# A change to a kernel

A Trainium2 kernel in raw Bass. Each change is traced through the code before it is run; then its result is given, and at the end why.

## The inputs

The reference program's inputs, by name, type and shape:

~~~text
x: float32 [8, 512, 256]
ctx_1024: float32 [8, 64, 256]
condB_tau: float32 [8]
fside_BxS2_0: float32 [8, 64]
condB_pt: float32 [8]
_lenS2: int32 [8]
L0_xcond_Wq: float32 [256, 256]
L0_xcond_bq: float32 [256]
L0_xcond_Wk: float32 [256, 256]
L0_xcond_bk: float32 [256]
L0_xcond_Wv: float32 [256, 256]
L0_xcond_bv: float32 [256]
L0_xcond_Wo: float32 [256, 256]
L0_xcond_bo: float32 [256]
L0_ffn_gate_w: float32 [256, 8]
L0_ffn_w1: float32 [8, 256, 512]
L0_ffn_b1: float32 [8, 512]
L0_ffn_ln1_g: float32 [8, 512]
L0_ffn_ln1_b: float32 [8, 512]
L0_ffn_w2: float32 [8, 512, 256]
L0_ffn_b2: float32 [8, 256]
L0_ffn_ln_g: float32 [256]
L0_ffn_ln_b: float32 [256]
L1_xcond_Wq: float32 [256, 256]
L1_xcond_bq: float32 [256]
L1_xcond_Wk: float32 [256, 256]
L1_xcond_bk: float32 [256]
L1_xcond_Wv: float32 [256, 256]
L1_xcond_bv: float32 [256]
L1_xcond_Wo: float32 [256, 256]
L1_xcond_bo: float32 [256]
L1_ffn_W1: float32 [256, 1024]
L1_ffn_b1: float32 [1024]
L1_ffn_quantum_phases: float32 [1024]
L1_ffn_quantum_weights_real: float32 [1024]
L1_ffn_quantum_weights_imag: float32 [1024]
L1_ffn_W2: float32 [1024, 256]
L1_ffn_b2: float32 [256]
L2_xcond_W_a: float32 [256, 256]
L2_xcond_W_c: float32 [256, 512]
L2_ffn_router_w: float32 [8, 256]
L2_ffn_w1: float32 [8, 1024, 256]
L2_ffn_b1: float32 [8, 1024]
L2_ffn_w2: float32 [8, 256, 1024]
L2_ffn_b2: float32 [8, 256]
L3_xcond_Wq: float32 [256, 256]
L3_xcond_bq: float32 [256]
L3_xcond_Wk: float32 [256, 256]
L3_xcond_bk: float32 [256]
L3_xcond_Wv: float32 [256, 256]
L3_xcond_bv: float32 [256]
L3_xcond_Wo: float32 [256, 256]
L3_xcond_bo: float32 [256]
L3_ffn_w_gate: float32 [1024, 256]
L3_ffn_w_up: float32 [1024, 256]
L3_ffn_w_down: float32 [256, 1024]
~~~

## The kernel

This version passes the check below. Parts that the changes do not touch are left out, as marked.

~~~python
from contextlib import ExitStack
import numpy as np
import concourse.bass as bass
from concourse import mybir
F32 = mybir.dt.float32
BF16 = mybir.dt.bfloat16
I32 = mybir.dt.int32
U32 = mybir.dt.uint32
ALU = mybir.AluOpType
ACT = mybir.ActivationFunctionType
AX = mybir.AxisListType
P = 128
NB, SEQ, D = 8, 512, 256
TPB = SEQ // P
NT = NB * TPB
DC = D // P
S = 64
# ... lines 18 to 24 left out
E, TOPK = 8, 2
F0, F1, F2, F3 = 512, 1024, 1024, 1024
NTILES = TOPK * NT + E - 1
EPS = 1e-5
MAGIC = 1.5 * 2.0 ** 23
TWO_PI = 2.0 * np.pi
WINDOW, DEV_POW = 16.0, 128.0
C_ID, C_TRI, C_ONE = 0, P, 2 * P
# ... lines 33 to 35 left out
C_P = C_L + S
C_E = C_P + 1
C_J = C_E + E
C_PART = C_J + NTILES
# ... lines 40 to 46 stand in the diff
    c[:, C_ID:C_ID + P] = np.eye(P)
    c[:, C_TRI:C_TRI + P] = p[:, None] < p[None, :]
    c[:, C_ONE:C_ONE + P] = 1.0
# ... lines 50 to 53 left out
    c[:, C_E:C_E + E] = E - np.arange(E)
    c[:, C_J:C_J + NTILES] = np.arange(NTILES)
    c[:, C_PART] = p
# ... lines 57 to 62 stand in the diff
        eng.wait_ge(sem, value)
def over_batches(eng, step, count=NB):
    step(0, 0, True, False)
    with eng.Fori(0, (count - 2) // 2) as i:
        step(i * 2 + 1, 1, False, False)
        step(i * 2 + 2, 0, False, False)
    step(count - 1, 1, False, True)
# ... lines 70 to 78 left out
class Core:
    def __init__(self, nc, ctx, a):
        self.nc, self.a = nc, a
        self.stale = []
        sem = lambda n: ctx.enter_context(nc.semaphore(n))
        self.zeroed, self.const_in = sem("zeroed"), sem("const_in")
# ... lines 85 to 88 left out
        sb = lambda n, s, d=F32: ctx.enter_context(nc.sbuf_tensor(n, s, d))
        self.x = sb("x_res", [P, NT * D])
        self.cst = sb("cst", [P, C_N])
# ... lines 92 to 102 left out
        self.x_in, self.small_in = [sem(f"x_in{b}") for b in range(NB)], sem("small_in")
        self.zs = nc.dram_tensor("rows_in", [(1 + NT) * P, D], F32, kind="Internal").ap()
# ... lines 105 to 111 stand in the diff
        self.arriving, self.loading = None, True
        self.f1_in, self.win_in, self.f3_in = sem("f1_in"), sem("win_in"), sem("f3_in")
# ... lines 114 to 119 stand in the diff
    ctx = ExitStack()
    sb = lambda n, s, d=F32: ctx.enter_context(nc.sbuf_tensor(n, s, d))
    def ps(name, shape, dtype=F32):
        size = int(np.prod(shape[1:]))
        words = size // (2 if dtype == BF16 else 1)
        at, taken[0] = taken[0], taken[0] + -(-words // BANK)
        assert taken[0] <= 8, name
        ap = k.psum[:, at * BANK:at * BANK + words]
        if dtype == BF16:
            ap = ap.bitcast(BF16)
        return ap if len(shape) == 2 else ap.rearrange("p (a b) -> p a b", a=shape[1])
    def sem(name):
        handle = ctx.enter_context(nc.semaphore(name))
        k.stale.append(handle)
        return handle
    return ctx, sb, ps, sem
# ... lines 136 to 147 left out
def load_stage(nc, k):
    ctx, sb, ps, sem = scoped(k)
    a = k.a
    with ctx:
        zero_set, ones_set = sem("ld_zero_set"), sem("ld_ones")
        with nc.Block() as block:
# ... lines 154 to 158 left out
            def _(act):
                act.dma_start(k.cst[:, :], a["cst"]).then_inc(k.small_in, 16)
# ... lines 161 to 174 left out
class Norm:
    def __init__(self, k, sem, name, shift=None):
        self.k, self.shift = k, shift
# ... lines 178 to 180 left out
    def statistics(self, dve, n, at=None):
        at = self.k.xt(n) if at is None else at
# ... lines 183 to 191 left out
    def root(self, pool, b):
        k, tiles = self.k, bass.ds(b * TPB, TPB)
# ... lines 194 to 203 left out
class LoopNorm(Norm):
    def moments(self, dve, b):
        k, ch = self.k, self.chain
        tiles = bass.ds(b * TPB, TPB)
# ... lines 208 to 221 left out
        k, tiles = self.k, bass.ds(b * TPB, TPB)
# ... lines 223 to 251 left out
        act.activation(got, got, ACT.Copy, scale=k.wt[0][:, n:n + 1]).then_inc(self.scaled, 1)
# ... lines 253 to 269 left out
def load_attention(eng, k, L, names="qkvo"):
    for c in names:
        eng.dma_start(k.att_w[c][:, :, :], k.a[f"L{L}_xcond_W{c}"]).then_inc(k.att_in, 16)
    for c in names:
        t, src = k.att_b["qkvo".index(c)], k.a[f"L{L}_xcond_b{c}"]
        eng.dma_start(t[:, :], src if c in "qk" else src.partition_broadcast(P)).then_inc(k.att_in, 16)
def attention(nc, k, L):
    ctx, sb, ps, sem = scoped(k)
    a = k.a
    nm = f"a{L}_"
    W = DC * GW
    SLOTS = HPC // 2
    with ctx:
# ... lines 283 to 286 left out
        shift = sb(nm + "shift", [P, NT])
        zT = sb(nm + "zT", [P, DC, SEQ])
# ... lines 289 to 292 left out
        of = sb(nm + "of", [P, 2, DK])
# ... lines 294 to 308 left out
        z_done, xb_done = sem(nm + "z_done"), sem(nm + "xb_done")
# ... lines 310 to 317 left out
        normed = NormedArrival(k, sb, sem, nm + "ar_", shift) if k.arriving == 0 else None
        k.arriving = None
        coming = arrival or normed
        in_norm = coming.norm if coming else Norm(k, sem, nm + "in", shift) if loading else None
        centred = in_norm.centred if in_norm else sem(nm + "centred")
        router = RouterFront(k, sb, sem, nm + "r_", L, 2) if L == 0 else None
        late_ps, late_copied = sem(nm + "late_ps"), sem(nm + "late_copied")
        out_norm = Norm(k, sem, nm + "out", k.shift if router else None)
# ... lines 326 to 329 left out
        if loading:
            rest = sb(nm + "rest", [P, NB * S])
# ... lines 332 to 334 left out
        with nc.Block() as block:
# ... lines 336 to 354 left out
            def _(pool):
# ... lines 356 to 359 left out
                for j in range(2):
                    pool.memset(of[j * S:(j + 1) * S, j, :], 1.0).then_inc(va_init, 1)
# ... lines 362 to 367 stand in the diff
                    pool.tensor_tensor(xs, xs, bo[:, None, :].to_broadcast([P, TPB, D]), ALU.add).then_inc(xb_done, 1)
# ... lines 369 to 386 left out
                for b in range(NB):
# ... lines 388 to 401 left out
                            normed.gain(pool, b + 3)
                    if in_norm and b + 2 < NB:
# ... lines 404 to 409 stand in the diff
                        for t in range(2, TPB):
                            arrival.add_first(pool, (b + 3) * TPB + t)
                    if not coming and b + 1 < NB:
                        add_bias(b + 1)
                    if router:
                        if b == 0:
                            pool.wait_ge(router.post_in, 16)
                        if b > 2:
                            router.add_post(pool, b - 3)
# ... lines 419 to 424 left out
            def _(pe):
                def turn(b, c):
                    if c == 0:
                        pe.wait_ge(z_done, b + 1)
# ... lines 429 to 470 left out
                def values(b, s, u):
# ... lines 472 to 474 left out
                    for c in range(DC):
                        for bank, own in ((val_b, True), (sum_b, False)):
                            for i in range(SLOTS):
                                slot = i // 2 * SLOTS + c * 2 + i % 2
# ... lines 479 to 666 left out
            def _(dve):
# ... lines 668 to 720 left out
                    def then(n, op):
                        op.then_inc(split, 1)
                        dve.wait_ge(split, n)
# ... lines 724 to 735 left out
                def step(b, s):
                    more = b + 1 < NB
                    for t in range(TPB):
# ... lines 739 to 760 left out
                        if normed:
                            if t == (0 if b else 1) and b + 3 < NB:
                                normed.sum_statistics(dve, b + 3)
                            if t == 2 and b + 2 < NB:
# ... lines 765 to 770 stand in the diff
                            for i in (0, 1):
# ... lines 772 to 831 left out
                if router:
                    take_logits(AHEAD - 1)
def dispatch(nc, k, L):
    ctx, sb, ps, sem = scoped(k)
    nm = f"r{L}_"
# ... lines 837 to 845 stand in the diff
            words = -(-width // (2 if dtype == BF16 else 1))
            at, taken[0] = taken[0], taken[0] + words
            assert taken[0] <= 3 * DC * SEQ
            part = work[:, at:at + words]
# ... lines 850 to 861 stand in the diff
        top = [sb(f"{nm}top{j}", [P, NT]) for j in range(TOPK)]
        gap, den = sb(nm + "gap", [P, NT]), sb(nm + "den", [P, NT])
        rank, turn_of, tile_of = (sb(nm + n, [P, TOPK * NT]) for n in ("rank", "turn", "tile"))
        cnt = [sb(f"{nm}cnt{j}", [P, E]) for j in range(3)]
# ... lines 866 to 886 stand in the diff
                sp.dma_start(k.zs[P + AHEAD * SEQ:P + NB * SEQ, :].rearrange("(t p) d -> p t d", p=P),
                             z.rearrange("p (t d) -> p t d", t=TPB)).then_inc(stored, 16)
                sp.wait_ge(selected, 2)
                load_expert_constants(sp, k, L)
                sp.wait_ge(stored, 16)
                sp.wait_ge(k.zeroed, 16)
# ... lines 893 to 915 stand in the diff
                    pe.wait_ge(lo_done, c + 1)
                    pe.wait_ge(slot_done, c + 1)
                    for i in range(NJ):
                        mm = pe.matmul(idb[:, 0:2 * NTILES], at_slot[s][:, i, :],
# ... lines 920 to 925 stand in the diff
                    act.wait_ge(zT_ps, t + 1)
                    act.activation(zT[:, :, t * P:(t + 1) * P], bank[t][:, 0:D].rearrange("p (c q) -> p c q", c=DC),
                                   ACT.Copy).then_inc(zT_copied, 1)
                for t in range(TPB):
                    n = EARLY + t
                    act.activation(z[:, t * D:(t + 1) * D], k.xt(n), ACT.Identity, bias=k.shift[:, n:n + 1],
                                   scale=k.rstd[:, n:n + 1]).then_inc(z_done, 1)
# ... lines 933 to 959 stand in the diff
                count = [0]
                def then(op):
# ... lines 962 to 969 stand in the diff
                        then(dve.tensor_reduce(largest, src, AX.X, ALU.max))
                        then(dve.tensor_tensor(found, src, bc(largest[:, :, None]), ALU.is_equal))
                        then(dve.tensor_tensor(found, found, bc(k.cst[:, None, C_E:C_E + E]), ALU.mult))
                        then(dve.tensor_reduce(code[:, tiles], found, AX.X, ALU.max))
                        then(dve.tensor_tensor(mine, found, bc(code[:, tiles, None]), ALU.is_equal))
                        if j == 0:
                            then(dve.scalar_tensor_tensor(rest[:, tiles, :], mine, -3e38, src, ALU.mult, ALU.add))
                            dve.sem_inc(selected, 1)
# ... lines 978 to 1000 stand in the diff
                then(dve.tensor_scalar(den[:, :], k.wt[1][:, :], 1.0, None, ALU.add))
                then(dve.reciprocal(k.wt[0][:, :], den[:, :]))
                then(dve.tensor_tensor(k.wt[1][:, :], k.wt[1][:, :], k.wt[0][:, :], ALU.mult))
                dve.wait_ge(place_ps, 1)
# ... lines 1005 to 1011 stand in the diff
                then(dve.tensor_scalar(turn_of[:, :], turn_of[:, :], MAGIC, None, ALU.add))
                then(dve.tensor_scalar(turn_of[:, :], turn_of[:, :], MAGIC, None, ALU.subtract))
                then(dve.scalar_tensor_tensor(slot16[:, :], turn_of[:, :], -float(P), rank[:, :], ALU.mult, ALU.add))
                then(dve.tensor_scalar(tiles[:, :], tiles[:, :], P - 1.0, 1.0 / P, ALU.add, ALU.mult))
                then(dve.tensor_scalar(tiles[:, :], tiles[:, :], -(0.5 - 0.5 / P), MAGIC, ALU.add, ALU.add))
                then(dve.tensor_scalar(tiles[:, :], tiles[:, :], MAGIC, None, ALU.subtract))
                src = tiles
                for sh, dst in ((1, cnt[1]), (2, cnt[2]), (4, cnt[1])):
                    dve.tensor_copy(dst[:, 0:sh], src[:, 0:sh]).then_inc(v, 1)
                    count[0] += 1
                    then(dve.tensor_tensor(dst[:, sh:E], src[:, sh:E], src[:, 0:E - sh], ALU.add))
                    src = dst
                end, start = cnt[1], cnt[2]
                then(dve.tensor_tensor(start[:, :], end[:, :], tiles[:, :], ALU.subtract))
                then(dve.tensor_tensor(each(prod), each(hot), start[:, None, :].to_broadcast([P, TOPK * NT, E]), ALU.mult))
                then(dve.tensor_reduce(tile_of[:, :], each(prod), AX.X, ALU.add))
                then(dve.tensor_tensor(tile16[:, :], tile_of[:, :], turn_of[:, :], ALU.add))
                for c in range(CHUNKS):
                    s, own = c % 2, slice(c * NJ, (c + 1) * NJ)
                    wait_pos(dve, ids_ps, c - 1)
                    dve.tensor_tensor(at_tile[s][:, :, :], tiles16[:, None, :].to_broadcast([P, NJ, NTILES]),
# ... lines 1033 to 1043 stand in the diff
                then(dve.tensor_scalar(over[:, :], row[:, :], float(P + NT * P), -float(NT * P), ALU.is_ge, ALU.mult))
                then(dve.tensor_tensor(k.src[:, :], row[:, :], over[:, :], ALU.add))
# ... lines 1046 to 1052 stand in the diff
    step(1, 1, True, lambda d: True)
    with eng.Fori(1, loop) as i:
        step(i * 2, 0, False, lambda d: True)
        step(i * 2 + 1, 1, False, lambda d: True)
    for j in range(2 * loop, NTILES):
        step(j, j % 2, False, lambda d, j=j: j + d < NTILES)
# ... lines 1059 to 1066 left out
def experts(nc, k, L):
    ctx, sb, ps, sem = scoped(k)
    a = k.a
    nm = f"e{L}_"
# ... lines 1071 to 1074 left out
    with ctx:
# ... lines 1076 to 1092 left out
        y_b = ps(nm + "py", [P, 512])
        x_in, y_out = k.row_in, k.row_out
        past = [16 * k.mixtures * ((NTILES + 1 - s) // 2) for s in range(2)]
# ... lines 1096 to 1236 left out
def experts_gelu(nc, k):
    ctx, sb, ps, sem = scoped(k)
    a = k.a
    nm = "e2_"
    F, FC = F2, F2 // P
    N1 = DC * F
    with ctx:
# ... lines 1244 to 1253 left out
        past = [16 * k.mixtures * ((NTILES + 1 - s) // 2) for s in range(2)]
        xT_ps, xT_copied, w_copied, h_ps, gelu_done, y_ps, y_done = (
            sem(nm + c) for c in ("xT_ps", "xT_copied", "w_copied", "h_ps", "gelu_done", "y_ps", "y_done"))
        owner = lambda eng, j: eng.value_load(k.owner[0:1, bass.ds(j, 1)], min_val=0, max_val=E - 1)
        with nc.Block() as block:
# ... lines 1259 to 1323 left out
            def _(dve):
# ... lines 1325 to 1329 left out
                def step(j, s, first, more):
# ... lines 1331 to 1334 left out
                    if not first:
                        wait_pos(dve, y_out[s], j * 8 + (past[s] - (8 if s else 0)))
# ... lines 1337 to 1343 left out
            def _(pool):
                for j in range(3):
                    fetch_rows(pool, k, j, xin, xT_ps)
                for j in range(NTILES):
                    if j + 3 < NTILES:
# ... lines 1349 to 1366 stand in the diff
        sp.wait_ge(self.z_done, TPB * (r + 1))
        sp.dma_start(self.k.zs[P + r * SEQ:P + (r + 1) * SEQ, :].rearrange("(t p) d -> p t d", p=P),
                     self.z[r % 2][:, :, :]).then_inc(self.stored[r % 2], 16)
    def all_stored(self, sp):
        for s in range(2):
            sp.wait_ge(self.stored[s], 16 * ((AHEAD + 1 - s) // 2))
    def normalise(self, act, m, centred):
        k, r, t = self.k, m // TPB, m % TPB
        if t == 0:
            act.wait_ge(centred, r + 1)
            if r > 1:
                act.wait_ge(self.copied, TPB * (r - 1))
                act.wait_ge(self.stored[r % 2], 16 * (r // 2))
        act.activation(self.z[r % 2][:, t, :], k.xt(m), ACT.Identity, bias=k.shift[:, m:m + 1],
                       scale=k.rstd[:, m:m + 1]).then_inc(self.z_done, 1)
    def turn(self, pe, m, dst):
        pe.wait_ge(self.z_done, m + 1)
        for c in range(DC):
            mm = pe.transpose(dst[:, c * P:(c + 1) * P], self.z[m // TPB % 2][:, m % TPB, c * P:(c + 1) * P], self.k.ident)
        return mm
    def logits(self, pe, r, dst, copied=None):
        pe.wait_ge(self.gate_in, 16)
# ... lines 1389 to 1408 stand in the diff
        self.k = k
# ... lines 1410 to 1420 stand in the diff
        eng.wait_ge(self.rows_in[b % R], 48 * (b // R) + 48)
    def fetch(self, sp, b):
        wait_pos(sp, self.x_done, b - R + 1)
        at = P + b * SEQ
        src = self.k.zs[at:at + SEQ, :].rearrange("(t p) d -> p t d", p=P)
        sp.dma_start(self.u[b % R], src).then_inc(self.rows_in[b % R], 16)
        for j in range(TOPK):
# ... lines 1428 to 1433 stand in the diff
            for t in range(TPB):
                n, at = b * TPB + t, self.u[b % R][:, t, :]
# ... lines 1436 to 1438 left out
                dve.scalar_tensor_tensor(at, self.y[j][b % R][:, t, :], self.k.wt[j][:, n:n + 1], at,
                                         ALU.mult, ALU.add).then_inc(done, 1)
    def scale(self, act, j, b):
        self.landed(act, b)
        for t in range(TPB):
            n, at = b * TPB + t, self.y[j][b % R][:, t, :]
            o = act.activation(at, at, ACT.Copy, scale=self.k.wt[j][:, n:n + 1])
        o.then_inc(self.scaled, 1)
    def sum(self, pool, b):
        u = self.u[b % R]
        for j, done in enumerate((self.part, self.summed)):
# ... lines 1450 to 1452 left out
            pool.tensor_tensor(u, u, self.y[j][b % R], ALU.add).then_inc(done, TPB)
# ... lines 1454 to 1458 left out
    def normalise_sum(self, act, b):
        act.wait_ge(self.u_norm.centred, b + 1)
        for t in range(TPB):
            n, at = b * TPB + t, self.u[b % R][:, t, :]
            o = act.activation(at, at, ACT.Identity, bias=self.u_shift[:, n:n + 1], scale=self.k.rstd[:, n:n + 1])
        o.then_inc(self.u_done, 1)
    def gain(self, eng, b):
        u = self.u[b % R]
# ... lines 1467 to 1473 stand in the diff
    def statistics(self, dve, b):
        dve.wait_ge(self.x_done, b + 1)
# ... lines 1476 to 1478 left out
def expert_rows(k, j, b):
    at = P + (j * NT + b * TPB) * P
    return k.ys[at:at + SEQ, :].rearrange("(t p) d -> p t d", p=P)
def load_expert_constants(eng, k, L):
    for t, (name, spread) in zip(k.expert_constants, (("b2", True), ("bt", False), ("b1", True), ("gt", False)
                                                      )[:4 if L == 0 else 2]):
        src = k.a[f"L{L}_ffn_{name}"]
        eng.dma_start(t[:, :], src.partition_broadcast(P) if spread else src).then_inc(k.const_in, 16)
        k.consts += 16
def mixture(nc, k, L):
    ctx, sb, ps, sem = scoped(k)
# ... lines 1490 to 1492 left out
        k.owner = sb(f"x{L}_owner", [1, NTILES], I32)
# ... lines 1494 to 1502 left out
def load_quantum(eng, k):
    for t, src in zip(k.f1, ("L1_ffn_W1", "L1_ffn_W2", "L1_ffn_par")):
        eng.dma_start(t[:, :, :], k.a[src]).then_inc(k.f1_in, 16)
    eng.dma_start(k.f1[3][:, :], k.a["L1_ffn_b2"].partition_broadcast(P)).then_inc(k.f1_in, 16)
def load_window(eng, k):
    wa, wc, pt, ln = k.win
    for t, src in ((wa, "L2_Wa"), (wc, "L2_Wc")):
        eng.dma_start(t[:, :, :], k.a[src]).then_inc(k.win_in, 16)
    for t, src in ((pt, "pt"), (ln, "len")):
        eng.dma_start(t[:, :], k.a[src].partition_broadcast(P)).then_inc(k.win_in, 16)
# ... lines 1513 to 1515 left out
def quantum_ffn(nc, k):
    ctx, sb, ps, sem = scoped(k)
    nm = "f1_"
# ... lines 1519 to 1521 left out
    with ctx:
# ... lines 1523 to 1525 left out
        zT = [sb(f"{nm}zT{s}", [P, DC, SEQ]) for s in range(2)]
# ... lines 1527 to 1534 left out
        z_done, b_done, zT_ps, zT_copied, h_ps, u_done, near_done, frac, sine, mixed, q_done, y_ps, x_added = (
            sem(nm + n) for n in ("z", "b", "zT_ps", "zT_copied", "h_ps", "u", "near", "frac", "sine",
                                  "mixed", "q", "y_ps", "x"))
        with nc.Block() as block:
# ... lines 1539 to 1542 left out
            def _(pool):
                pool.wait_ge(w_in, 64)
                def bias(b):
                    pool.wait_ge(z_done, b + 1)
                    xs = k.x[:, bass.ds(b * (TPB * D), TPB * D)].rearrange("p (t d) -> p t d", t=TPB)
# ... lines 1548 to 1569 left out
                def then(op):
                    n[0] += 1
                    op.then_inc(v, 1)
                    dve.wait_ge(v, n[0])
# ... lines 1574 to 1728 left out
def window_attention(nc, k):
    ctx, sb, ps, sem = scoped(k)
    nm = "a2_"
    a = k.a
    with ctx:
        wa, wc, pt, ln = k.win
        lo, hi, lf = sb(nm + "lo", [P, NB]), sb(nm + "hi", [P, NB]), sb(nm + "lf", [P, NB])
# ... lines 1736 to 1739 left out
        zT = [sb(f"{nm}zT{s}", [P, DC, SEQ]) for s in range(2)]
# ... lines 1741 to 1750 left out
        router, r_ps = RouterFront(k, sb, sem, nm + "r_", 2, 1), sem(nm + "r_ps")
# ... lines 1752 to 1759 left out
        with nc.Block() as block:
# ... lines 1761 to 1777 left out
            def _(dve):
                n = [0]
                def then(op):
                    n[0] += 1
                    op.then_inc(v, 1)
                    dve.wait_ge(v, n[0])
# ... lines 1784 to 1808 left out
                def softmax(b, s, between):
                    p = pr[s][:, :, :]
                    at = lambda t: t[:, bass.ds(b, 1), :].to_broadcast([P, TPB, S])
# ... lines 1812 to 1816 left out
                    dve.tensor_tensor(p, p, at(neg), ALU.add).then_inc(s_masked, 1)
                    dve.wait_ge(s_masked, b + 1)
                    dve.tensor_reduce(mx[:, :], p, AX.X, ALU.max).then_inc(s_max, 1)
                    dve.wait_ge(s_max, b + 1)
                    dve.tensor_tensor(p, p, bt(mx), ALU.subtract).then_inc(s_sub, 1)
                    between()
                    dve.wait_ge(e_done, b + 1)
                    dve.tensor_reduce(sm[:, :], p, AX.X, ALU.add).then_inc(s_sum, 1)
# ... lines 1825 to 1828 left out
                def residual(b, s):
                    dve.wait_ge(t_done, (b + 1) * TPB)
                    xs = k.x[:, bass.ds(b * (TPB * D), TPB * D)].rearrange("p (t d) -> p t d", t=TPB)
                    dve.tensor_tensor(xs, th[s][:, :, :], xs, ALU.add).then_inc(x_added, 1)
# ... lines 1833 to 1837 left out
                def step(b, s, after):
# ... lines 1839 to 1841 left out
                    if after(2):
# ... lines 1843 to 1848 stand in the diff
                for b in range(NB):
                    step(b, b % 2, lambda d, b=b: b + d < NB)
                residual(NB - 1, 1)
# ... lines 1852 to 1857 stand in the diff
            def _(act):
                act.wait_ge(v, 2)
                act.activation(gauss[:, :], dist[:, :], ACT.Exp, scale=-1.0 / DEV_POW).then_inc(ga, 1)
                def copy(b, s):
                    act.wait_ge(zT_ps, b + 1)
                    wait_pos(act, y_ps, (b - 1) * TPB)
                    act.activation(zT[s][:, :, :], bank[:, :, :], ACT.Copy).then_inc(zT_copied, 1)
                def take_rows(r, half, rb=rb):
                    act.wait_ge(r_ps, 2 * r + half + 1)
                    to = router.zT[0][:, :, half * 2 * P:(half + 1) * 2 * P].rearrange("p c (t q) -> p t c q", t=2)
                    act.activation(to, rb[:, :].rearrange("p (t c q) -> p t c q", t=2, c=DC),
                                   ACT.Copy).then_inc(router.copied, 2)
                def take_logits(r):
                    act.wait_ge(router.lg_ps, r + 1)
                    act.activation(router.taken(r), tb[:, D:LG], ACT.Copy).then_inc(router.lg_read, 1)
                def step(b, s, after):
# ... lines 1874 to 1880 left out
                    act.activation(pT[:, :], tb[:, 0:TPB // 2 * P], ACT.Copy).then_inc(t_copied, 1)
# ... lines 1882 to 1989 left out
        self.z_done, self.z_max, self.z_clip, self.z_scale, self.z_round = (
            sem(nm + n) for n in ("z_head", "z_max", "z_clip", "z_scale", "z_round"))
# ... lines 1992 to 2043 left out
def ternary_ffn(nc, k, out):
    ctx, sb, ps, sem = scoped(k)
    nm = "f3_"
    a = k.a
    FC = F3 // P
    with ctx:
# ... lines 2050 to 2065 left out
        z_done, z_max, z_clip, z_scale, z_gain, z_round, x_ps, x_copied = (
            sem(nm + n) for n in ("z", "z_max", "z_clip", "z_scale", "z_gain", "z_round", "x_ps", "x_copied"))
# ... lines 2068 to 2070 left out
        stored = sem(nm + "stored")
# ... lines 2072 to 2074 left out
        with nc.Block() as block:
# ... lines 2076 to 2185 left out
            def _(pe):
# ... lines 2187 to 2216 left out
                def step(b, s, after):
                    for t in range(TPB):
                        m = b * TPB + t
                        ahead = (m + 2, t + 2, s) if t < TPB - 2 else (m + 2, t + 2 - TPB, 1 - s)
# ... lines 2221 to 2242 left out
            def _(sp):
                def step(b, s, first, last):
                    sp.wait_ge(x_added, b * TPB + TPB)
                    xs = k.x[:, bass.ds(b * (TPB * D), TPB * D)].rearrange("p (t d) -> p t d", t=TPB)
# ... lines 2247 to 2254 left out
def store_stage(nc, k, out):
    ctx, sb, ps, sem = scoped(k)
    with ctx:
        stored = sem("stored")
        with nc.Block() as block:
            @block.sync
            def _(sp):
                for b in range(NB):
                    sp.dma_start(out[b].rearrange("(t p) d -> p t d", p=P),
                                 k.x[:, b * TPB * D:(b + 1) * TPB * D].rearrange("p (t d) -> p t d", t=TPB)
                                 ).then_inc(stored, 16)
                sp.wait_ge(stored, 16 * NB)
def build(nc, a, out, stages="a0 m0 a1 f1 w2 m2 a3 f3"):
    nothing = lambda sp: None
    with ExitStack() as ctx:
# ... lines 2270 to 2275 left out
        room = lambda n, words: weights.enter_context(nc.sbuf_tensor(n, [P, words], F32))
        def run(st, ahead=nothing):
# ... lines 2278 to 2295 left out
        def first_stage(st):
            return todo[0] == st
# ... lines 2298 to 2304 stand in the diff
        if "m0" in todo:
            run("m0")
            weights.close()
        if "m2" in todo:
            before = k.w_count if "m0" in todo else 0
# ... lines 2310 to 2316 stand in the diff
                    sb("f1_b2", [P, D]))
            k.win = (sb("a2_wa", [P, DC, D]), sb("a2_wc", [P, 2 * DC, D]), sb("a2_pt", [P, NB]),
# ... lines 2319 to 2358 left out
    for L in (0, 1, 3):
# ... lines 2360 to 2366 left out
    for L, w1, w2 in ((0, i["L0_ffn_w1"], i["L0_ffn_w2"]),
                      (2, i["L2_ffn_w1"].transpose(0, 2, 1), i["L2_ffn_w2"].transpose(0, 2, 1))):
# ... lines 2369 to 2397 left out
~~~

## The check

Each version is built for the chip and then run in the instruction-level simulator with its race detector on. The run must end, and the outputs must be finite and agree with the reference within bounds. A version can fail by a data race, a semaphore race, a deadlock, NaN or inf, wrong values, a read of memory that it has not written, or a refusal by the build. The simulator fills memory that was never written with NaN and refuses most reads of bytes that still belong to an earlier tile. The race detector takes semaphore waits and drains, with what follows from them, as order. Queue order serves between TensorE's matmuls and transposes, except in the row-tile case below; on another engine it does not order a compute instruction's write after an earlier compute instruction's read, whatever the distance. It also counts as data races, when nothing orders them, two engines on one PSUM bank and 32-partition quadrant, reads included; two matmuls from different row tiles of one tiling mode into one bank and quadrant; and two Pool instructions in which different Q7 cores both read or both write the same 16 partitions, the cores being counted from each operand's start partition. A wait on an engine's compute instruction covers its earlier compute instructions. Most reads of SBUF or PSUM bytes last written under another tensor's name are refused, padding included.

## Change 1, to the kernel above

~~~diff
--- before.py
+++ after.py
@@ -40,7 +40,11 @@
 C_HI = C_PART + 1
 C_I = C_HI + TOPK * NT
 C_SPARE = C_I + P
-C_N = C_SPARE + NTILES
+C_MINE = C_SPARE + NTILES
+C_WHEN = C_MINE + 1
+C_N = C_WHEN + 2
+GQ = P // TPB
+ROUTE = NB * P + NT * E + E + DC * GQ
 def constants():
     c = np.zeros((P, C_N), np.float32)
     p = np.arange(P)
@@ -57,6 +61,9 @@
     c[:, C_HI:C_HI + TOPK * NT] = 1 + np.arange(TOPK * NT)
     c[:, C_I:C_I + P] = p
     c[:, C_SPARE:C_SPARE + NTILES] = P * (1 + TOPK * NT + np.arange(NTILES)) + p[:, None]
+    c[:, C_MINE] = E - p % E
+    for i in range(2):
+        c[:, C_WHEN + i] = i * (NT // 2) + p // E
     return c
 def wait_pos(eng, sem, value):
     if not (isinstance(value, int) and value <= 0):
@@ -105,7 +112,7 @@
         self.ys = nc.dram_tensor("rows_out", [(1 + TOPK * NT + NTILES) * P, D], F32, kind="Internal").ap()
         self.src, self.dst = (sb(n, [P, NTILES], U32) for n in ("src", "dst"))
         self.wt = [sb(f"wt{j}", [P, NT]) for j in range(TOPK)]
-        self.gate, self.shift = sb("gate", [P, DC, E]), sb("shift", [P, NT])
+        self.shift = sb("shift", [P, NT])
         self.att_w = {c: sb("att_w" + c, [P, DC, D]) for c in "qkvo"}
         self.att_b = [sb("att_b" + c, [P, DC if c in "qk" else D]) for c in "qkvo"]
         self.att_in, self.att_loads = sem("att_in"), 0
@@ -114,6 +121,14 @@
         self.ident = self.cst[:, C_ID:C_ID + P]
     def xt(self, n):
         return self.x[:, bass.ds(n * D, D)]
+    def set_route(self, room):
+        at = NB * P
+        self.lgT = room[:, 0:at].rearrange("p (b q) -> p b q", b=NB)
+        both = room[:, at:at + NT * E + E].bitcast(BF16)
+        self.earlier = [both[:, i * (NT * E + E):i * (NT * E + E) + NT * E] for i in range(2)]
+        self.same = [both[:, i * (NT * E + E) + NT * E:(i + 1) * (NT * E + E)] for i in range(2)]
+        at += NT * E + E
+        self.gate = room[:, at:at + DC * GQ].rearrange("p (c e) -> p c e", c=DC)
 BANK = 512
 def scoped(k):
     nc, taken = k.nc, [0]
@@ -362,6 +377,8 @@
                 pool.wait_ge(va_init, 2)
                 if ternary:
                     ternary.constants(pool)
+                if router:
+                    router.clear_gate(pool)
                 def add_bias(b):
                     pool.wait_ge(z_done, b + 1)
                     xs = k.x[:, b * (TPB * D):(b + 1) * (TPB * D)].rearrange("p (t d) -> p t d", t=TPB)
@@ -404,6 +421,8 @@
                         in_norm.root(pool, b + 2)
                     if normed and b + 3 < NB:
                         normed.add_sum(pool, b + 3)
+                    if normed and b == 2:
+                        normed.add_post(pool)
                     if b >= lag:
                         out_norm.root(pool, b - lag)
                     if arrival and b + 3 < NB:
@@ -765,6 +784,8 @@
                                 normed.statistics(dve, b + 2)
                         if loading and b + 2 < NB and t == 1:
                             statistics(b + 2)
+                        if router and n == 2:
+                            router.order(dve)
                         if t == 3 - lag and b >= lag:
                             out_norm.moments(dve, b - lag)
                         if ternary and t == 1:
@@ -837,9 +858,6 @@
     NJ = TOPK * NT // CHUNKS
     EARLY = AHEAD * TPB
     with ctx:
-        gate = k.gate
-        if L == 0:
-            post_b, post_in = sb(nm + "post_b", [P, D]), sem(nm + "post_in")
         work = sb(nm + "work", [P, 4 * DC * SEQ])
         taken = [0]
         def late(width, dtype=F32):
@@ -850,12 +868,11 @@
             return part.bitcast(BF16) if dtype == BF16 else part
         z = work[:, 3 * DC * SEQ:4 * DC * SEQ]
         zT = work[:, 0:DC * SEQ].rearrange("p (c q) -> p c q", c=DC)
-        lgt = k.lgt.rearrange("p (t e) -> p t e", t=NT)
         eq, rest = (sb(nm + n, [P, NT, E]) for n in ("eq", "rest"))
         chosen = k.zero[:, :].rearrange("p (t e) -> p t e", t=NT)
         old = {c: k.att_w[c][:, :, :].rearrange("p c d -> p (c d)") for c in "qkvo"}
         hot, prod = (old[c].rearrange("p (j t e) -> p j t e", j=TOPK, t=NT) for c in "vo")
-        ahead, total = [prod[:, 0, :, :], rest], eq
+        counts = sb(nm + "counts", [P, 2, P], BF16)
         code = sb(nm + "code", [P, NT])
         slots16, tiles16 = sb(nm + "slots16", [P, P], BF16), sb(nm + "tiles16", [P, NTILES], BF16)
         slot16, tile16 = (sb(nm + n, [P, TOPK * NT], BF16) for n in ("slot16", "tile16"))
@@ -866,21 +883,22 @@
         at_slot = [old[c].bitcast(BF16).rearrange("p (i q) -> p i q", i=NJ) for c in "qk"]
         at_tile = [late(NJ * NTILES, BF16).rearrange("p (i t) -> p i t", i=NJ) for s in range(2)]
         names = [late(NJ * 2 * NTILES, BF16).rearrange("p (i a t) -> p i a t", i=NJ, a=2) for s in range(2)]
-        ended = late(NTILES * E).rearrange("p (t e) -> p t e", t=NTILES)[0:1, :, :]
-        last = late(NTILES)[0:1, :]
+        past, whose, mine = late(E), late(1), late(NTILES)
         ids = late(2 * NTILES).rearrange("p (a t) -> p a t", a=2)
         row, over = late(NTILES), late(NTILES)
         bank, lg = [ps(f"{nm}bank{t}", [P, 512]) for t in range(TPB)], ps(nm + "lg", [P, 512])
-        pp, idb = ps(nm + "pp", [P, 512]), ps(nm + "ids", [P, 512])
-        (stored, z_done, zT_ps, zT_copied, lg_ps, lg_read, selected, v, chosen_done, place_ps, gap_done, gap_exp,
-         hot_done, slot_done, hi_done, lo_done, ids_ps) = (
-            sem(nm + c) for c in ("stored", "z_done", "zT_ps", "zT_copied", "lg_ps", "lg_read", "selected", "v",
-                                  "chosen", "place_ps", "gap", "gap_exp", "hot", "slot", "hi", "lo", "ids_ps"))
+        early = ps(nm + "early", [P, 2 * 512])
+        pp, idb = (early[:, i * 512:(i + 1) * 512] for i in range(2))
+        told = ps(nm + "told", [P, 512])
+        by_tile = lambda t: t.rearrange("p (t x) -> p t x", x=GQ)[:, :, 0:E]
+        (stored, z_done, zT_ps, zT_copied, early_ps, lgT_ps, lgT_copied, lg_ps, selected, v, chosen_done, count_ps,
+         count_copied, place_ps, gap_done, gap_exp, hot_done, slot_done, hi_done, lo_done, ids_ps, owned, owner_ps) = (
+            sem(nm + c) for c in ("stored", "z_done", "zT_ps", "zT_copied", "early_ps", "lgT_ps", "lgT_copied", "lg_ps",
+                                  "selected", "v", "chosen", "count_ps", "counts", "place_ps", "gap", "gap_exp", "hot",
+                                  "slot", "hi", "lo", "ids_ps", "owned", "owner_ps"))
         with nc.Block() as block:
             @block.sync
             def _(sp):
-                if L == 0:
-                    sp.dma_start(post_b[:, :], k.a["L0_ffn_ln_b"].partition_broadcast(P)).then_inc(post_in, 16)
                 for b in range(NB):
                     k.late(sp, b)
                 sp.wait_ge(z_done, TPB)
@@ -893,23 +911,30 @@
             @block.tensor
             def _(pe):
                 flat = lambda t: t.rearrange("p t e -> p (t e)")
+                for b in range(AHEAD):
+                    mm = pe.transpose(early[:, b * P:(b + 1) * P], k.lgT[:, b, :], k.ident)
+                mm.then_inc(early_ps, 1)
                 for t in range(TPB):
                     pe.wait_ge(z_done, t + 1)
                     for c in range(DC):
                         mm = pe.transpose(bank[t][:, c * P:(c + 1) * P], z[:, t * D + c * P:t * D + (c + 1) * P], k.ident)
                     mm.then_inc(zT_ps, 1)
-                for t in range(TPB):
-                    pe.wait_ge(zT_copied, t + 1)
-                    for c in range(DC):
-                        mm = pe.matmul(lg[:, t * E:(t + 1) * E], zT[:, c, t * P:(t + 1) * P], gate[:, c, :],
-                                       start=(c == 0), stop=(c == DC - 1))
-                mm.then_inc(lg_ps, 1)
+                pe.wait_ge(zT_copied, TPB)
+                gate_products(pe, k, zT, lg[:, 0:P]).then_inc(lgT_ps, 1)
+                pe.wait_ge(lgT_copied, 1)
+                pe.transpose(lg[:, P:2 * P], k.lgT[:, AHEAD, :], k.ident).then_inc(lg_ps, 1)
                 pe.wait_ge(chosen_done, 1)
+                for i in range(2):
+                    mm = pe.matmul(told[:, i:i + 1], flat(chosen)[:, i * P:(i + 1) * P], k.cst[:, C_ONE:C_ONE + 1],
+                                   start=True, stop=True)
+                mm.then_inc(count_ps, 1)
                 pe.matmul(pp[:, 0:NT * E], k.cst[:, C_TRI:C_TRI + P], flat(chosen), start=True, stop=False)
-                pe.wait_ge(chosen_done, 2)
-                pe.matmul(pp[:, 0:NT * E], k.cst[:, C_ONE:C_ONE + P], flat(total[:, :, :]), start=False, stop=True)
-                pe.matmul(pp[:, NT * E:NT * E + E], k.cst[:, C_ONE:C_ONE + P], ahead[STEPS % 2][:, NT - 1, :],
-                          start=True, stop=True).then_inc(place_ps, 1)
+                pe.wait_ge(count_copied, 1)
+                for i in range(2):
+                    pe.matmul(told[:, E:2 * E], counts[:, i, :], k.same[i], start=(i == 0), stop=(i == 1))
+                for i in range(2):
+                    mm = pe.matmul(pp[:, 0:NT * E], counts[:, i, :], k.earlier[i], start=False, stop=(i == 1))
+                mm.then_inc(place_ps, 1)
                 for c in range(CHUNKS):
                     s = c % 2
                     pe.wait_ge(hi_done, c + 1)
@@ -920,6 +945,9 @@
                                        names[s][:, i, :, :].rearrange("p a t -> p (a t)"),
                                        start=(c == 0 and i == 0), stop=(c == CHUNKS - 1 and i == NJ - 1))
                     mm.then_inc(ids_ps, 1)
+                pe.wait_ge(owned, 1)
+                pe.matmul(told[:, P:P + NTILES], k.cst[:, C_ONE:C_ONE + P], mine[:, :],
+                          start=True, stop=True).then_inc(owner_ps, 1)
             @block.scalar
             def _(act):
                 def copy(t):
@@ -933,27 +961,27 @@
                     if t > 0:
                         copy(t - 1)
                 copy(TPB - 1)
+                act.wait_ge(lgT_ps, 1)
+                act.activation(k.lgT[:, AHEAD, :], lg[:, 0:P], ACT.Copy).then_inc(lgT_copied, 1)
+                act.wait_ge(count_ps, 1)
+                act.activation(counts[:, :, :], told[:, 0:2, None].to_broadcast([P, 2, P]),
+                               ACT.Copy).then_inc(count_copied, 1)
                 act.wait_ge(gap_done, 1)
                 act.activation(k.wt[1][:, :], gap[:, :], ACT.Exp).then_inc(gap_exp, 1)
                 for c in range(CHUNKS):
                     s = c % 2
                     act.wait_ge(hot_done, c + 1)
-                    for i in range(NJ // 2):
+                    for i in range(HI_ACT):
                         act.activation(names[s][:, i, 0, :], at_tile[s][:, i, :], ACT.Copy, scale=1.0 + c * NJ + i)
                     act.activation(names[s][:, :, 1, :], at_tile[s][:, :, :], ACT.Copy,
                                    scale=k.cst[:, C_PART:C_PART + 1]).then_inc(lo_done, 1)
             @block.gpsimd
             def _(pool):
-                if L == 0:
-                    pool.wait_ge(post_in, 16)
-                    pool.wait_ge(z_done, TPB)
-                    xs = k.x[:, AHEAD * (TPB * D):NB * (TPB * D)].rearrange("p (t d) -> p t d", t=TPB)
-                    pool.tensor_tensor(xs, xs, post_b[:, None, :].to_broadcast([P, TPB, D]), ALU.add)
                 for c in range(CHUNKS):
                     s = c % 2
                     pool.wait_ge(hot_done, c + 1)
-                    hi = k.cst[:, C_HI + c * NJ + NJ // 2:C_HI + (c + 1) * NJ, None].to_broadcast([P, NJ // 2, NTILES])
-                    pool.tensor_tensor(names[s][:, NJ // 2:, 0, :], at_tile[s][:, NJ // 2:, :], hi,
+                    hi = k.cst[:, C_HI + c * NJ + HI_ACT:C_HI + (c + 1) * NJ, None].to_broadcast([P, NJ - HI_ACT, NTILES])
+                    pool.tensor_tensor(names[s][:, HI_ACT:, 0, :], at_tile[s][:, HI_ACT:, :], hi,
                                        ALU.mult).then_inc(hi_done, 1)
             @block.vector
             def _(dve):
@@ -962,8 +990,7 @@
                     count[0] += 1
                     op.then_inc(v, 1)
                     dve.wait_ge(v, count[0])
-                def select(tiles):
-                    src = lgt[:, tiles, :]
+                def select(tiles, src):
                     bc = lambda t: t.to_broadcast([P, tiles.stop - tiles.start, E])
                     for j in range(TOPK):
                         largest, mine, found = top[j][:, tiles], hot[:, j, tiles, :], eq[:, tiles, :]
@@ -978,23 +1005,12 @@
                             src = rest[:, tiles, :]
                 then(dve.tensor_copy(slots16[:, :], k.cst[:, C_I:C_I + P]))
                 then(dve.tensor_copy(tiles16[:, :], k.cst[:, C_J:C_J + NTILES]))
-                select(slice(0, EARLY))
+                dve.wait_ge(early_ps, 1)
+                select(slice(0, EARLY), by_tile(early[:, 0:AHEAD * P]))
                 dve.wait_ge(lg_ps, 1)
-                dve.tensor_copy(lgt[:, EARLY:NT, :], lg[:, 0:TPB * E].rearrange("p (t e) -> p t e", t=TPB)
-                                ).then_inc(lg_read, 1)
-                dve.wait_ge(lg_read, 1)
-                select(slice(EARLY, NT))
+                select(slice(EARLY, NT), by_tile(lg[:, P:2 * P]))
                 dve.wait_ge(k.zeroed, 16)
                 then(dve.tensor_tensor(chosen[:, :, :], hot[:, 0, :, :], hot[:, 1, :, :], ALU.add))
-                dve.sem_inc(chosen_done, 1)
-                src = chosen
-                for i in range(STEPS):
-                    sh, dst = 1 << i, ahead[(i + 1) % 2]
-                    dve.tensor_copy(dst[:, 0:sh, :], src[:, 0:sh, :]).then_inc(v, 1)
-                    count[0] += 1
-                    then(dve.tensor_tensor(dst[:, sh:NT, :], src[:, sh:NT, :], src[:, 0:NT - sh, :], ALU.add))
-                    src = dst
-                then(dve.tensor_tensor(total[:, :, :], src[:, :, :], chosen[:, :, :], ALU.subtract))
                 dve.sem_inc(chosen_done, 1)
                 dve.tensor_tensor(gap[:, :], top[1][:, :], top[0][:, :], ALU.subtract).then_inc(gap_done, 1)
                 dve.wait_ge(gap_exp, 1)
@@ -1005,7 +1021,7 @@
                 both = lambda t: t[:, :, :, :].rearrange("p j t e -> p j (t e)")
                 each = lambda t: t[:, :, :, :].rearrange("p j t e -> p (j t) e")
                 tiles = cnt[0]
-                then(dve.tensor_copy(tiles[:, :], pp[:, NT * E:NT * E + E]))
+                then(dve.tensor_copy(tiles[:, :], told[:, E:2 * E]))
                 then(dve.tensor_tensor(both(prod), both(hot), pp[:, None, 0:NT * E].to_broadcast([P, TOPK, NT * E]), ALU.mult))
                 then(dve.tensor_reduce(rank[:, :], each(prod), AX.X, ALU.add))
                 then(dve.tensor_scalar(turn_of[:, :], rank[:, :], 1.0 / P, -(0.5 - 0.5 / P), ALU.mult, ALU.add))
@@ -1033,11 +1049,10 @@
                                       tile16[:, own, None].to_broadcast([P, NJ, NTILES]), ALU.is_equal).then_inc(hot_done, 1)
                     dve.tensor_tensor(at_slot[s][:, :, :], slots16[:, None, :].to_broadcast([P, NJ, P]),
                                       slot16[:, own, None].to_broadcast([P, NJ, P]), ALU.is_equal).then_inc(slot_done, 1)
-                wide = lambda t: t.to_broadcast([1, NTILES, E])
-                then(dve.tensor_tensor(ended[:, :, :], wide(k.cst[0:1, C_J:C_J + NTILES, None]), wide(end[0:1, None, :]),
-                                       ALU.is_ge))
-                then(dve.tensor_reduce(last[:, :], ended[:, :, :], AX.X, ALU.add))
-                then(dve.tensor_scalar(k.owner[:, :], last[:, :], E - 1.0, None, ALU.min))
+                then(dve.tensor_scalar(past[:, :], end[:, :], k.cst[:, C_PART:C_PART + 1], None, ALU.is_le))
+                then(dve.tensor_reduce(whose[:, :], past[:, :], AX.X, ALU.add))
+                then(dve.tensor_scalar(mine[:, :], k.ident[:, 0:NTILES], whose[:, :], None, ALU.mult))
+                dve.sem_inc(owned, 1)
                 dve.wait_ge(ids_ps, CHUNKS)
                 then(dve.tensor_copy(ids[:, :, :], idb[:, 0:2 * NTILES].rearrange("p (a t) -> p a t", a=2)))
                 then(dve.scalar_tensor_tensor(row[:, :], ids[:, 0, :], float(P), ids[:, 1, :], ALU.mult, ALU.add))
@@ -1046,7 +1061,9 @@
                 then(dve.scalar_tensor_tensor(over[:, :], row[:, :], float(P), k.cst[:, C_SPARE:C_SPARE + NTILES],
                                               ALU.is_lt, ALU.mult))
                 then(dve.tensor_tensor(k.dst[:, :], row[:, :], over[:, :], ALU.add))
-CHUNKS, STEPS = 8, 5
+                dve.wait_ge(owner_ps, 1)
+                then(dve.tensor_scalar(k.owner[:, :], told[0:1, P:P + NTILES], E - 1.0, None, ALU.min))
+CHUNKS, HI_ACT = 8, 6
 def over_tiles(eng, step, ahead):
     loop = (NTILES - ahead) // 2
     step(0, 0, True, lambda d: True)
@@ -1349,18 +1366,38 @@
                         fetch_rows(pool, k, j + 3, xin, xT_ps)
                     send_rows(pool, k, j, y, y_done)
                 rows_sent(pool, k)
+def gate_products(pe, k, zT, dst):
+    for c in range(DC):
+        for t in range(TPB):
+            mm = pe.matmul(dst[t * GQ:(t + 1) * GQ, :], k.gate[:, c, :], zT[:, c, t * P:(t + 1) * P],
+                           start=(c == 0), stop=(c == DC - 1))
+    return mm
 class RouterFront:
     def __init__(self, k, sb, sem, nm, L, buffers):
         self.k, self.L = k, L
         self.z = [sb(f"{nm}z{s}", [P, TPB, D]) for s in range(2)]
         self.zT = [sb(f"{nm}zT{s}", [P, DC, SEQ]) for s in range(buffers)]
-        self.gate_in, self.z_done, self.copied, self.lg_ps, self.lg_read = (
-            sem(nm + n) for n in ("gate_in", "z_done", "copied", "lg_ps", "lg_read"))
+        self.gate_zero, self.gate_in, self.z_done, self.copied, self.lg_ps, self.lg_read, self.same_done = (
+            sem(nm + n) for n in ("gate_zero", "gate_in", "z_done", "copied", "lg_ps", "lg_read", "same"))
         self.stored = [sem(f"{nm}stored{s}") for s in range(2)]
         if L == 0:
             self.post_b, self.post_in = sb(nm + "post_b", [P, D]), sem(nm + "post_in")
+    def clear_gate(self, pool):
+        pool.memset(self.k.gate[:, :, :], 0.0).then_inc(self.gate_zero, 1)
+    def order(self, dve):
+        k = self.k
+        for i in range(2):
+            dve.tensor_scalar(k.same[i], k.cst[:, C_E:C_E + E], k.cst[:, C_MINE:C_MINE + 1], None,
+                              ALU.is_equal).then_inc(self.same_done, 1)
+        dve.wait_ge(self.same_done, 2)
+        for i in range(2):
+            dve.scalar_tensor_tensor(k.earlier[i].rearrange("p (t e) -> p t e", t=NT),
+                                     k.cst[:, C_J:C_J + NT, None].to_broadcast([P, NT, E]),
+                                     k.cst[:, C_WHEN + i:C_WHEN + i + 1],
+                                     k.same[i][:, None, :].to_broadcast([P, NT, E]), ALU.is_gt, ALU.mult)
     def load(self, sp):
-        sp.dma_start(self.k.gate[:, :, :], self.k.a[f"L{self.L}_gate"]).then_inc(self.gate_in, 16)
+        sp.wait_ge(self.gate_zero, 1)
+        sp.dma_start(self.k.gate[:, :, 0:E], self.k.a[f"L{self.L}_gate"]).then_inc(self.gate_in, 16)
         if self.L == 0:
             sp.dma_start(self.post_b[:, :], self.k.a["L0_ffn_ln_b"].partition_broadcast(P)).then_inc(self.post_in, 16)
     def store(self, sp, r):
@@ -1389,20 +1426,16 @@
         pe.wait_ge(self.copied, TPB * (r + 1) if copied is None else copied)
         wait_pos(pe, self.lg_read, r)
         zT = self.zT[r % len(self.zT)]
-        for t in range(TPB):
-            for c in range(DC):
-                mm = pe.matmul(dst[:, t * E:(t + 1) * E], zT[:, c, t * P:(t + 1) * P], self.k.gate[:, c, :],
-                               start=(c == 0), stop=(c == DC - 1))
-        mm.then_inc(self.lg_ps, 1)
+        gate_products(pe, self.k, zT, dst).then_inc(self.lg_ps, 1)
     def taken(self, r):
-        return self.k.lgt[:, r * TPB * E:(r + 1) * TPB * E]
+        return self.k.lgT[:, r, :]
     def add_post(self, pool, r):
         k = self.k
         pool.wait_ge(self.z_done, TPB * (r + 1))
         xs = k.x[:, r * (TPB * D):(r + 1) * (TPB * D)].rearrange("p (t d) -> p t d", t=TPB)
         pool.tensor_tensor(xs, xs, self.post_b[:, None, :].to_broadcast([P, TPB, D]), ALU.add)
 AHEAD = NB - 1
-LG = D + TPB * E
+LG = D + P
 R = 3
 class NormedArrival:
     def __init__(self, k, sb, sem, nm, shift):
@@ -1410,11 +1443,12 @@
         part = lambda i: k.w2[:, i * (TPB * D):(i + 1) * (TPB * D)].rearrange("p (t d) -> p t d", t=TPB)
         self.u = [part(r) for r in range(R)]
         self.y = [[part(R + R * j + r) for r in range(R)] for j in range(TOPK)]
-        self.g = sb(nm + "g", [P, D])
+        self.g, self.post_b = sb(nm + "g", [P, D]), sb(nm + "post_b", [P, D])
         self.u_shift = sb(nm + "u_shift", [P, NT])
         self.rows_in = [sem(f"{nm}rows_in{r}") for r in range(R)]
         self.g_in, self.scaled, self.part, self.summed, self.u_done, self.u_scaled, self.x_done = (
             sem(nm + c) for c in ("g_in", "scaled", "part", "summed", "u_done", "u_scaled", "x_done"))
+        self.post_in, self.post_done = sem(nm + "post_in"), sem(nm + "post_done")
         self.u_norm = Norm(k, sem, nm + "u", self.u_shift)
         self.norm = Norm(k, sem, nm + "in", shift)
     def landed(self, eng, b):
@@ -1428,6 +1462,8 @@
             sp.dma_start(self.y[j][b % R], expert_rows(self.k, j, b)).then_inc(self.rows_in[b % R], 16)
         if b == 0:
             sp.dma_start(self.g[:, :], self.k.a["L0_ffn_ln_g"].partition_broadcast(P)).then_inc(self.g_in, 16)
+        if b == R:
+            sp.dma_start(self.post_b[:, :], self.k.a["L0_ffn_ln_b"].partition_broadcast(P)).then_inc(self.post_in, 16)
     def sum_alone(self, dve, b):
         self.landed(dve, b)
         for j in range(TOPK):
@@ -1467,7 +1503,13 @@
         eng.wait_ge(self.g_in, 16)
         eng.wait_ge(self.u_done, b + 1)
         eng.tensor_tensor(u, u, self.g[:, None, :].to_broadcast([P, TPB, D]), ALU.mult).then_inc(self.u_scaled, 1)
+    def add_post(self, pool):
+        xs = self.k.x[:, AHEAD * (TPB * D):NB * (TPB * D)].rearrange("p (t d) -> p t d", t=TPB)
+        pool.wait_ge(self.post_in, 16)
+        pool.tensor_tensor(xs, xs, self.post_b[:, None, :].to_broadcast([P, TPB, D]), ALU.add).then_inc(self.post_done, 1)
     def add_sum(self, eng, b):
+        if b == AHEAD:
+            eng.wait_ge(self.post_done, 1)
         xs = self.k.x[:, b * (TPB * D):(b + 1) * (TPB * D)].rearrange("p (t d) -> p t d", t=TPB)
         eng.wait_ge(self.u_scaled, b + 1)
         eng.tensor_tensor(xs, xs, self.u[b % R], ALU.add).then_inc(self.x_done, 1)
@@ -1843,6 +1885,8 @@
                         normalise(b + 2, s)
                     if not is_first(b):
                         statistics(b - 1)
+                    else:
+                        router.order(dve)
                 normalise(1, 1)
                 dve.wait_ge(ga, 1)
                 prepare(0, 0)
@@ -1852,6 +1896,7 @@
                 statistics(NB - 1)
             @block.gpsimd
             def _(pool):
+                router.clear_gate(pool)
                 for b in range(NB):
                     norm.root(pool, b)
             @block.scalar
@@ -2298,7 +2343,7 @@
         if "m0" in todo:
             k.w1, k.w2 = room("m0_w1", E * DC * F0), room("m0_w2", E * F0 // P * D)
             k.w_count = 16 * 2 * E
-            k.lgt = room("m0_lgt", NT * E)
+            k.set_route(room("m0_route", ROUTE))
             k.late = (lambda eng, b: m0_weights(eng) if b == 0 else None) if first_stage("m0") else lambda eng, b: None
         if "a0" in todo:
             run("a0", m0_weights if "m0" in todo else nothing)
@@ -2310,7 +2355,7 @@
             k.w_count = before + 16 * 2 * E
             k.w2 = room("m2_w2", E * F2 // P * D)
             k.b2_room = room("x2_b2", E * D)
-            k.lgt = k.b2_room[:, 0:NT * E]
+            k.set_route(k.b2_room[:, 0:ROUTE])
         with ExitStack() as small:
             sb = lambda n, s, d=F32: small.enter_context(nc.sbuf_tensor(n, s, d))
             k.f1 = (sb("f1_w1", [P, DC, F1]), sb("f1_w2", [P, F1 // P, D]), sb("f1_par", [P, 4, F1 // P]),
~~~

### Trace

1. Hunks in order.
 - Constants: `C_MINE`, `C_WHEN` (2 columns), `GQ` = 32, `ROUTE` = 1024+264+64 = 1352 words.
 - Core: `k.gate` loses its own tensor. `set_route` carves `lgT`, `earlier`, `same` and `gate` from one room.
 - Attention: `clear_gate`, `order` and `normed.add_post` are added.
 - Dispatch: post load and add removed, `counts` added, PSUM becomes `early` (2 banks) and `told`. Transposed logits and count matmuls replace the prefix steps, and the owner comes through PE. `HI_ACT` = 6.
 - RouterFront: `gate_products`, `gate_zero`, `same_done`, `lgT`, `LG` = 384.
 - NormedArrival: `post_b`, `post_in`, `post_done`.
 - Window: `order` and `clear_gate`.
 - Build: rooms `m0_route`, and `k.b2_room[:, 0:ROUTE]` for layer 2.

2. Constants. Partition p of half i stands for flat column i·128+p, so tile i·16+p//8 and expert p%8. `C_MINE` is 8−p%8 and `C_E` is 8−e, so equality picks e = p%8. `C_WHEN+i` is i·16+p//8, matching. `C_J` has 71 columns, so 32 can be read.

3. Does `set_route` slice legally? `both` is 264 words, or 528 bf16. Half 0 takes 0:256 and 256:264; half 1 takes 264:520 and 520:528. Gate sits at words 1288:1352 as [P, 2, 32]. `m0_route` has 1352 words; `b2_room` has E*D = 2048. All in range.

4. Gate. `clear_gate` zeroes all 64 columns and increments `gate_zero`. `load` waits for 1, then writes columns 0:8. The PE waits `gate_in` 16. Columns 8:32 are therefore written zeros, not NaN.

5. `gate_products`. lhsT is [128, 32], rhs [128, 128], out partitions t·32 to t·32+31, 128 columns. With c outer, could the start at t=1, c=0 clear t=0's bits? The Trainium skill's PSUM page puts the cleared region at the bank times the quadrants written, so each t clears only its own quadrant. K is 128 throughout, so only column tiles differ and no row tile does. The c=1 products accumulate correctly.

6. PSUM count in dispatch: bank 4, lg 1, early 2, told 1, total 8, which `assert taken[0] <= 8` admits. The seven early transposes fill columns 0:896, four per bank, none crossing at 512. `by_tile` gives 28 tiles of 32 columns, first 8 taken, equal to `EARLY`. The last batch uses lg[:, 128:256] and gives 4 tiles. Its transpose waits `lgT_copied`, raised by the ACT copy of lg[:, 0:128], so PE and ACT do not meet in that bank. DVE waits `lg_ps`.

7. `pp` aliases early's first bank. Its first write follows `wait_ge(chosen_done, 1)`, after both selects, whose reads are each closed by `then`. Ordered.

8. Count chain. `told[:, i]` = chosen half i transposed times ones, raising `count_ps`. The second start clears bits but not column 0's data. ACT broadcasts to bf16 `counts`; values reach at most 128, exact. PE waits `count_copied` before writing told[:, 8:16], and DVE reads after `place_ps`, on a later PE matmul. The `pp` group opens with the triangle product and gains two bf16 products without start; no start falls on that bank between. Result: rank inside the tile plus earlier tiles. Correct.

9. Who else writes the bytes of `k.same` and `k.earlier` while those matmuls are pending? In layer 2 they are words 1024:1288 of `x2_b2`. The SP queue in dispatch has `sp.wait_ge(selected, 2)` then `load_expert_constants(sp, k, L)`. For L=2 that function loads ("b2", True) and ("bt", False), and b2 is `partition_broadcast` to all 128 partitions. The assignment of `k.expert_constants` is left out, but the room is named `x2_b2`, has exactly E*D = 2048 words, and is called `b2_room`. A b2 load fills words 0:2048.

10. When does `selected` reach 2? In each `select`, `dve.sem_inc(selected, 1)` comes at j == 0, once `rest` is made. That guarded the old `lgt`, whose last reader was that instruction. By hand: select(0:28) gives 1; select(28:32), j=0, gives 2. Then come j=1, the `chosen` add and `chosen_done`. Only after that does PE issue `told[:, E:2 * E], counts[:, i, :], k.same[i]` and `k.earlier[i]`.

11. Is there another order from those PE reads to the DMA? Before the load SP waits on `z_done` and `selected`; neither follows `count_copied` or `place_ps`. `stored` and `zeroed` are waited after the load. PE in turn waits `chosen_done` and `count_copied`, neither of which follows `const_in`. So DMA write and PE read of words 1024:1288 are unordered either way. If the DMA lands first, float b2 bytes read as bf16 would also spoil ranks.

12. The rest of the room: `lgT` and `gate` are last read before `lg_ps`, and `selected` 2 follows that wait, so they are safe. In layer 0 the room is separate `m0_route`, and no printed expert constant names it, so m0 does not meet this.

13. Owner. `whose[p]` counts ends at or below p, `mine` is the identity times it, and the ones product gives whose[j] in told[0:1, 128:199]. `owned` follows `then`; DVE waits `owner_ps`. NTILES 71 fits in 128 partitions. Correct.

14. `HI_ACT`: ACT writes slices 0:6, Pool 6:8, disjoint, and `lo_done` covers the earlier ACT work. `wait_ge(hi_done)` stays. The removed `lg_read`, `post_in` and second `chosen_done` leave no printed wait behind.

15. Arrival post. fetch(3) loads `post_b` after `x_done` 1. Pool at b=2 waits `post_in`, adds to batch 7, and `add_sum(7)` at b=4 waits `post_done`. No cycle appears. `order` waits its own two increments before reading `same`. Attention's logits destination is left out.

16. Space: route adds 1096 words and `post_b` 256; the totals cannot be formed from the printed lines.

17. Weighing: the finding of steps 9 to 11 concerns a stage in the default list and holds on every schedule, resting only on the b2 constant living in `b2_room`. No earlier fault appears in a0, m0 or a1. The forecast is a data race in layer 2's dispatch, between the SP load of b2 and the PE reads of `k.same` and `k.earlier`; wrong values are the next candidate.

Verdict before the run: it fails with a data race (chance of passing: 7 in 100).

### Result

The version failed with a data race.

~~~text
RaceCondition: Single-core race (core 0)
READ(x2_b2) without proper synchronization with prior op WRITE(x2_b2) that updates const_in to 80, but this READ only waited on const_in >= 64. The prior op is SDMA packets on HWDGE queue of SP (qSPDynamicHW) engines 0,1,2,3,4,5,6,7,8,9,10,11,12,13,14,15 (#137 on engine 0).
Prior Instruction I-10779 :  SP DMACopy wait:S[r2_selected]>=2 out=[dt.float32@x2_b2_set:[[2048, 128], [1, 2048]]] in=[dt.float32@in_L2_ffn_b2_set:[[0, 128], [1, 2048]]] queue=qSPDynamicHW mode=Copy oob_is_err=True cce_op=AluOpType.bypass single_packet=False ant_dge_precooked=True  update:S[const_in]+=16
Current Instruction I-10820 :  PE Matmult wait:S[r2_counts]>=1 out=[dt.float32@psum_set+3592:[[4096, 128], [1, 8]]] in=[dt.bfloat16@x2_b2_set+2304:[[4096, 128], [1, 8]], dt.bfloat16@r2_counts_set:[[256, 128], [1, 128]]] start_tensor_calc=True stop_tensor_calc=False tile_size=(128, 128) tile_position=(0, 0) 
~~~

## Trying a fix

Steps 9 to 11 found this: I-10779 is the b2 load behind `r2_selected` 2; I-10820 reads `k.same[0]`, bf16 offset 2304, as 2*1024+256 gives. The load must follow the last such PE read, which raises `place_ps`; waiting there keeps the shared room.

~~~diff
--- before.py
+++ after.py
@@ -906,4 +906,5 @@
                              z.rearrange("p (t d) -> p t d", t=TPB)).then_inc(stored, 16)
                 sp.wait_ge(selected, 2)
+                sp.wait_ge(place_ps, 1)
                 load_expert_constants(sp, k, L)
                 sp.wait_ge(stored, 16)
~~~

`place_ps` is raised by the last `k.earlier` product, so its completion covers every PE read of `lgT`, `gate`, `same` and `earlier`. No printed instruction leading to it needs the b2 load or a later SP step, so no cycle appears. No space or count changes. Layer 0's dispatch ran the same new products without a race. What remains is a value error or a fault in the later stages, neither yet reached by the run. Chance of passing: 88 in 100.

The patched version passed the check.

The run confirms that the added `sp.wait_ge(place_ps, 1)` cures the race and closes no cycle in the simulator (not run on a chip). The kept `sp.wait_ge(selected, 2)` is now redundant. The b2 load gives up its overlap with the count products. Layer 0 waits too, though its tables lie in `m0_route`, so that likely adds more order than needed. A room of their own for the layer 2 tables would also do, if space allows.

## Why change 1 failed

A DMA may overwrite a shared room only after the last read of what the room holds now. By the Trainium skill's overview page the engines are ordered only through semaphores. The Trainium skill's TensorE page says matmuls complete in program order, so `place_ps` covers the `k.same` reads. Before the change `k.lgt` was last read by the step that `selected` followed. On a chip b2 bytes may spoil ranks and tile counts (not run).

The trace in hindsight. The forecast was right. Steps 9 to 11 decided it. Step 9 rested on the left-out assignment of `k.expert_constants`; the message confirms it with a 2048-element write to `x2_b2`. Two wordings are false. Step 6, "four per bank": seven transposes put four in the first bank and three in the second. Step 11, "neither of which follows `const_in`": the message shows the read ordered behind const_in >= 64, though not behind the 80 that this load reaches. Neither changes the finding. The patched version's pass settles the doubt over the attention's logits destination in step 15 for the simulator only.

To carry over. When new tables move into a room that a later DMA overwrites, list every reader of the enlarged range and check that the DMA's wait follows the last one, not merely the last reader of the old contents.
